# First full version of a raw Bass kernel for a pre-norm attention and binarized FFN block, with hand-written semaphores over 16 token groups

A Trainium2 kernel in raw Bass, reviewed for correctness before it was run.

## The reference

~~~python
import numpy as np
import jax
import jax.numpy as jnp
def _softmax(x, axis=-1):
    return jax.nn.softmax(x, axis=axis)
def _gelu(x):
    return jax.nn.gelu(x, approximate=True)
def _silu(x):
    return jax.nn.silu(x)
def _sigmoid(x):
    return jax.nn.sigmoid(x)
def _layernorm(x, axis=-1, eps=1e-05):
    m = jnp.mean(x, axis=axis, keepdims=True)
    v = jnp.var(x, axis=axis, keepdims=True)
    return (x - m) / jnp.sqrt(v + eps)
def _scatter_add(tgt, idx, src, axis=0):
    return tgt.at[idx].add(src)
def _segment_sum(src, seg, n):
    return jax.ops.segment_sum(src, seg, n)
kernel_name = 'mk_seq_preln_d1_jaxref_r8_22c363'
def setup_inputs(seed: int=0):
    np.random.seed(seed)
    _w = jnp.asarray
    def _L0_attn_setup():
        import jax, jax.numpy as jnp
        import numpy as np
        DIM = 128
        HEADS = 16
        DIM_HEAD = 64
        SOFTCLAMP = 50.0
        def _rmsnorm(x, w):
            eps = jnp.finfo(x.dtype).eps
            var = jnp.mean(jnp.square(x), axis=-1, keepdims=True)
            return x * jax.lax.rsqrt(var + eps) * w
        def _head_rmsnorm(x, gamma):
            norm = jnp.linalg.norm(x, axis=-1, keepdims=True)
            normed = x / jnp.maximum(norm, 1e-12)
            scale = (gamma + 1.0) * DIM_HEAD ** 0.5
            return normed * scale[None, :, None, :]
        key = jax.random.key(seed)
        ks = jax.random.split(key, 7)
        b, n = (4, 256)
        di = HEADS * DIM_HEAD
        s = 0.02
        return {'tokens': jax.random.normal(ks[0], (b, n, DIM), dtype=jnp.float32), 'norm_w': jnp.ones((DIM,), dtype=jnp.float32), 'Wq': jax.random.normal(ks[1], (DIM, di), dtype=jnp.float32) * s, 'Wkv': jax.random.normal(ks[2], (DIM, 2 * di), dtype=jnp.float32) * s, 'Wo': jax.random.normal(ks[3], (di, DIM), dtype=jnp.float32) * s, 'q_gamma': jnp.zeros((HEADS, DIM_HEAD), dtype=jnp.float32), 'k_gamma': jnp.zeros((HEADS, DIM_HEAD), dtype=jnp.float32)}
    _L0_attn_in = _L0_attn_setup()
    def _L0_ffn_setup():
        import jax, jax.numpy as jnp
        import numpy as np
        def _binarize(w):
            alpha = jax.lax.stop_gradient(jnp.mean(jnp.abs(w), axis=1, keepdims=True))
            bw = alpha * jnp.sign(w)
            return w + jax.lax.stop_gradient(bw - w)
        key = jax.random.key(seed)
        k1, k2, k3, k4, k5 = jax.random.split(key, 5)
        D, H = (128, 512)
        x = jax.random.normal(k1, (64, 196, D), dtype=jnp.float32)
        w1 = jax.random.normal(k2, (H, D), dtype=jnp.float32) * 0.02
        b1 = jax.random.normal(k3, (H,), dtype=jnp.float32) * 0.02
        w2 = jax.random.normal(k4, (D, H), dtype=jnp.float32) * 0.02
        b2 = jax.random.normal(k5, (D,), dtype=jnp.float32) * 0.02
        return {'x': x, 'w1': w1, 'b1': b1, 'w2': w2, 'b2': b2}
    _L0_ffn_in = _L0_ffn_setup()
    _d = {'L0_attn_tokens': _L0_attn_in['tokens'], 'L0_attn_norm_w': _L0_attn_in['norm_w'], 'L0_attn_Wq': _L0_attn_in['Wq'], 'L0_attn_Wkv': _L0_attn_in['Wkv'], 'L0_attn_Wo': _L0_attn_in['Wo'], 'L0_attn_q_gamma': _L0_attn_in['q_gamma'], 'L0_attn_k_gamma': _L0_attn_in['k_gamma'], 'L0_ffn_w1': _L0_ffn_in['w1'], 'L0_ffn_b1': _L0_ffn_in['b1'], 'L0_ffn_w2': _L0_ffn_in['w2'], 'L0_ffn_b2': _L0_ffn_in['b2']}
    _x0 = _d['L0_attn_tokens']
    _d['L0_attn_tokens'] = jax.random.normal(jax.random.fold_in(jax.random.key(seed), 1), (32, 256, 128), dtype=_x0.dtype)
    del _x0
    return _d
def reference(L0_attn_tokens, L0_attn_norm_w, L0_attn_Wq, L0_attn_Wkv, L0_attn_Wo, L0_attn_q_gamma, L0_attn_k_gamma, L0_ffn_w1, L0_ffn_b1, L0_ffn_w2, L0_ffn_b2):
    def _L0_attn_ref(tokens, norm_w, Wq, Wkv, Wo, q_gamma, k_gamma):
        import jax, jax.numpy as jnp
        import numpy as np
        DIM = 128
        HEADS = 16
        DIM_HEAD = 64
        SOFTCLAMP = 50.0
        def _rmsnorm(x, w):
            eps = jnp.finfo(x.dtype).eps
            var = jnp.mean(jnp.square(x), axis=-1, keepdims=True)
            return x * jax.lax.rsqrt(var + eps) * w
        def _head_rmsnorm(x, gamma):
            norm = jnp.linalg.norm(x, axis=-1, keepdims=True)
            normed = x / jnp.maximum(norm, 1e-12)
            scale = (gamma + 1.0) * DIM_HEAD ** 0.5
            return normed * scale[None, :, None, :]
        b, n, _ = tokens.shape
        x = _rmsnorm(tokens, norm_w)
        q = x @ Wq
        kv = x @ Wkv
        k, v = jnp.split(kv, 2, axis=-1)
        split = lambda t: t.reshape(b, n, HEADS, DIM_HEAD).transpose(0, 2, 1, 3)
        q, k, v = (split(q), split(k), split(v))
        q = _head_rmsnorm(q, q_gamma)
        k = _head_rmsnorm(k, k_gamma)
        sim = jnp.einsum('bhid,bhjd->bhij', q, k)
        sim = jnp.tanh(sim / SOFTCLAMP) * SOFTCLAMP
        sim = sim * DIM_HEAD ** (-0.5)
        attn = jax.nn.softmax(sim, axis=-1)
        out = jnp.einsum('bhij,bhjd->bhid', attn, v)
        out = out.transpose(0, 2, 1, 3).reshape(b, n, HEADS * DIM_HEAD)
        return out @ Wo
    def _L0_ffn_ref(x, w1, b1, w2, b2):
        import jax, jax.numpy as jnp
        import numpy as np
        def _binarize(w):
            alpha = jax.lax.stop_gradient(jnp.mean(jnp.abs(w), axis=1, keepdims=True))
            bw = alpha * jnp.sign(w)
            return w + jax.lax.stop_gradient(bw - w)
        bw1 = _binarize(w1)
        h = jnp.einsum('bsd,hd->bsh', x, bw1) + b1
        h = jax.nn.gelu(h, approximate=False)
        bw2 = _binarize(w2)
        out = jnp.einsum('bsh,dh->bsd', h, bw2) + b2
        return out
    x = L0_attn_tokens
    x = x + _L0_attn_ref(_layernorm(x, axis=-1), L0_attn_norm_w, L0_attn_Wq, L0_attn_Wkv, L0_attn_Wo, L0_attn_q_gamma, L0_attn_k_gamma)
    x = x + _L0_ffn_ref(_layernorm(x, axis=-1), L0_ffn_w1, L0_ffn_b1, L0_ffn_w2, L0_ffn_b2)
    return x
_drawn_inputs = setup_inputs
def setup_inputs(seed=0):
    import zlib
    import numpy as np
    out = dict(_drawn_inputs(seed))
    spreads = {'L0_attn_norm_w': (1.0, 0.6), 'L0_attn_q_gamma': (0.0, 0.8), 'L0_attn_k_gamma': (0.0, 0.8)}
    factors = {'L0_attn_Wq': 3.321,
     'L0_attn_Wkv': 2.939,
     'L0_attn_Wo': 2.93,
     'L0_ffn_b1': 8.0,
     'L0_ffn_b2': 2.775}
    for name, (base, spread) in spreads.items():
        noise = np.random.default_rng([zlib.crc32(name.encode()), seed]).standard_normal(out[name].shape)
        drawn = base * np.exp(spread * noise) if base else spread * noise
        out[name] = jnp.asarray(drawn.astype(out[name].dtype))
    for name, factor in factors.items():
        out[name] = (out[name] * factor).astype(out[name].dtype)
    return out
~~~

## The kernel

A first version; none has passed the check yet.

The kernel runs the block on groups of two sequences (512 tokens), software-pipelined: while group g goes through scores, softmax and values, group g+1 is normalised and projected and group g-1 gets its output projection and FFN. Small matmul jobs are numbered and alternate between two PSUM banks, with `work_full` and `work_taken` as the handshake. The q, k, v and first FFN matmuls use fp16 high/low splits. Reciprocal norms and softmax denominators are split into three bf16 parts and broadcast to head rows by selector matmuls. Tokens are prefetched two groups ahead into two `x_in` buffers, and dynamic loops cover groups 1 to 14.

~~~python
import concourse.bass as bass
from concourse import mybir
from contextlib import ExitStack
BATCH, SEQ, DIM = 32, 256, 128
HEADS, DH = 16, 64
HIDDEN = 512
P = 128
TOK = 2 * SEQ
GROUPS = BATCH * SEQ // TOK
NTT = TOK // P
PAIRS = HEADS // 2
INNER = HEADS * DH
QKT = 2 * PAIRS
HT = HIDDEN // P
VECS = 2 * PAIRS + HT + 2
KT = SEQ // P
WSCALE = 64.0
SOFTCLAMP = 50.0
LN_EPS = 1e-5
RMS_EPS = 1.1920928955078125e-07
NORM_FLOOR = 1e-12
PREP, FIN, NORM = "prep", "fin", "norm"
def _norm(j):
    return [(NORM, "nq", j), (NORM, "nk", j)]
def _jobs(group, kind, indices):
    return [(group, kind, i) for i in indices]
SLOTS = [
    (_norm(1), _jobs(PREP, "x", [0]), []),
    (_norm(2) + _jobs(FIN, "ob", range(8)) + _jobs(PREP, "qk", range(0, 4)) + _jobs(FIN, "wo", [0]), [], []),
    (_norm(3) + _jobs(PREP, "ss", [0]) + _jobs(FIN, "ta", [0]) + _jobs(PREP, "v", range(0, 4)), [], []),
    (_norm(4) + _jobs(PREP, "qk", range(4, 8)) + _jobs(FIN, "t2", [0]), [], []),
    (_norm(5) + _jobs(PREP, "ss", [1]) + _jobs(PREP, "v", range(4, 8)) + _jobs(FIN, "h", range(HT)), [], []),
    (_norm(6) + _jobs(PREP, "qk", range(8, 12)), _jobs(FIN, "y", [0]), []),
    (_norm(7) + _jobs(PREP, "ss", [2]) + _jobs(PREP, "qk", range(12, 16)) + _jobs(FIN, "ty", [0]), [],
     _jobs(PREP, "ss", [3])),
    ([], [(PREP, "nq", 0), (PREP, "nk", 0)], []),
]
FIRST = (_jobs(PREP, "x", [0])
         + [job for i in range(4) for job in _jobs(PREP, "qk", range(4 * i, 4 * i + 4))
            + _jobs(PREP, "v", range(2 * i, 2 * i + 2)) + _jobs(PREP, "ss", [i])]
         + [(PREP, "nq", 0), (PREP, "nk", 0)])
LAST = (_jobs(FIN, "ob", range(8)) + _jobs(FIN, "wo", [0]) + _jobs(FIN, "ta", [0]) + _jobs(FIN, "t2", [0])
        + _jobs(FIN, "h", range(HT)) + _jobs(FIN, "y", [0]) + _jobs(FIN, "ty", [0]))
def slot_jobs(slot, prep, fin):
    keep = {NORM: True, PREP: prep, FIN: fin}
    return [[job for job in part if keep[job[0]]] for part in SLOTS[slot]]
def iteration_jobs(prep, fin):
    return [job[1:] for s in range(PAIRS) for part in slot_jobs(s, prep, fin) for job in part]
FULL = iteration_jobs(True, True)
START0 = len(FIRST)
START1 = START0 + len(iteration_jobs(True, False))
def job_number(g, kind, i, prep=True, fin=True):
    at = iteration_jobs(prep, fin).index((kind, i))
    if isinstance(g, int) and g == 0:
        return START0 + at
    return (g - 1) * len(FULL) + (START1 + at)
START_LAST = START1 + (GROUPS - 2) * len(FULL) + len(iteration_jobs(False, True))
def build(nc, x, wq, wkv, wo, w1, w2, vectors, sel32, sel16, out):
    f32, f16, bf16 = mybir.dt.float32, mybir.dt.float16, mybir.dt.bfloat16
    ALU = mybir.AluOpType
    ACT = mybir.ActivationFunctionType
    AX = mybir.AxisListType
    x_g = x.rearrange("(g s) (t p) d -> g p s t d", s=2, p=P)
    out_g = out.rearrange("(g s) (t p) d -> g p s t d", s=2, p=P)
    with ExitStack() as ctx:
        def sb(name, shape, dt=f32):
            return ctx.enter_context(nc.sbuf_tensor(name, shape, dt))
        def sem(name):
            return ctx.enter_context(nc.semaphore(name))
        consts = sb("consts", [P, P + 4 * 32 + PAIRS * 32 + 2])
        ident = consts[:, 0:P]
        sum_sel = consts[:, P:P + 128].rearrange("p (i m) -> p i m", i=4)
        den_sel = consts[:, 2 * P:2 * P + PAIRS * 32].rearrange("p (j m) -> p j m", j=PAIRS)
        neg_mask = consts[:, 2 * P + PAIRS * 32:2 * P + PAIRS * 32 + 2]
        spread = sb("spread", [P, 2, QKT, P], bf16)
        w_hi = sb("w_hi", [P, 3 * INNER], f16)
        w_lo = sb("w_lo", [P, 3 * INNER], f16)
        wo_sb = sb("wo_sb", [P, PAIRS, DIM])
        sgn1T = sb("sgn1T", [P, HIDDEN], f16)
        sgn2T = sb("sgn2T", [P, HT, P])
        small = sb("small", [P, VECS + HT + 1])
        gq, gk = small[:, 0:PAIRS], small[:, PAIRS:2 * PAIRS]
        b1_sb = small[:, 2 * PAIRS:2 * PAIRS + HT]
        b2_sb, nw = small[:, VECS - 2:VECS - 1], small[:, VECS - 1:VECS]
        alpha1, alpha2 = small[:, VECS:VECS + HT], small[:, VECS + HT:VECS + HT + 1]
        minus_half = sb("minus_half", [P, TOK])
        x_in = [sb(f"x_in{b}", [P, NTT, DIM]) for b in range(2)]
        stat1 = sb("stat1", [P, NTT, 6])
        mom1 = sb("mom1", [P, NTT, 2])
        var1 = sb("var1", [P, NTT])
        rms1 = sb("rms1", [P, NTT])
        xn = sb("xn", [P, NTT, DIM])
        xT_hi = sb("xT_hi", [P, TOK], f16)
        xT_lo = sb("xT_lo", [P, TOK], f16)
        raw = sb("raw", [P, QKT, TOK])
        squares = sb("squares", [P, 4, TOK])
        sumsq = sb("sumsq", [P, TOK])
        rnorm = sb("rnorm", [P, TOK])
        part_n = sb("part_n", [P, TOK], bf16)
        rn3 = [sb(f"rn3_{b}", [P, TOK], bf16) for b in range(2)]
        v_sb = [sb(f"v_sb{b}", [P, NTT, INNER]) for b in range(2)]
        khat = [sb(f"khat{b}", [P, TOK]) for b in range(2)]
        qhat = [sb(f"qhat{b}", [P, 2, TOK]) for b in range(2)]
        probs = [[sb(f"probs{b}{e}", [P, 2 * KT * SEQ]) for e in range(2)] for b in range(2)]
        o_sb = sb("o_sb", [P, PAIRS, TOK])
        rden = sb("rden", [P, SEQ])
        part_d = sb("part_d", [P, SEQ], bf16)
        rd3 = sb("rd3", [P, SEQ], bf16)
        x_res = sb("x_res", [P, NTT, DIM])
        aT = sb("aT", [P, TOK])
        x1 = sb("x1", [P, NTT, DIM])
        stat2 = sb("stat2", [P, NTT, 6])
        mom2 = sb("mom2", [P, NTT, 2])
        var2 = sb("var2", [P, NTT])
        rstd2 = sb("rstd2", [P, NTT])
        xn2 = sb("xn2", [P, NTT, DIM])
        x2T_hi = sb("x2T_hi", [P, TOK], f16)
        x2T_lo = sb("x2T_lo", [P, TOK], f16)
        hid = sb("hid", [P, HT, TOK])
        yT = sb("yT", [P, TOK])
        out_sb = sb("out_sb", [P, NTT, DIM])
        score = ctx.enter_context(nc.psum_tensor("score", [P, 2, 2 * KT * SEQ], f32))
        work = ctx.enter_context(nc.psum_tensor("work", [P, 2, TOK], f32))
        o_ps = ctx.enter_context(nc.psum_tensor("o_ps", [P, TOK], f32))
        den_ps = ctx.enter_context(nc.psum_tensor("den_ps", [P, 2 * SEQ], f32))
        weights_loaded = sem("weights_loaded")
        setup_step = sem("setup_step")
        signs_turned = sem("signs_turned")
        x_loaded = sem("x_loaded")
        res_loaded = sem("res_loaded")
        stored = sem("stored")
        work_full = sem("work_full")
        work_taken = sem("work_taken")
        row_stats1 = sem("row_stats1")
        moments1 = sem("moments1")
        var1_ready = sem("var1_ready")
        rms1_ready = sem("rms1_ready")
        x_normed = sem("x_normed")
        squared = sem("squared")
        rnorm_ready = sem("rnorm_ready")
        rnorm_parts = sem("rnorm_parts")
        scores_full = sem("scores_full")
        scores_taken = sem("scores_taken")
        probs_ready = sem("probs_ready")
        pv_done = sem("pv_done")
        o_taken = sem("o_taken")
        rden_parts = sem("rden_parts")
        row_stats2 = sem("row_stats2")
        moments2 = sem("moments2")
        var2_ready = sem("var2_ready")
        rstd2_ready = sem("rstd2_ready")
        x1_normed = sem("x1_normed")
        gelu_done = sem("gelu_done")
        halves_ready = sem("halves_ready")
        x_high = sem("x_high")
        x1_high = sem("x1_high")
        block = ctx.enter_context(nc.Block())
        SETUP_STEPS = 17
        def run(eng, first, iteration, last):
            first()
            iteration(0, 0, True, False)
            with eng.Fori(0, (GROUPS - 2) // 2) as k:
                iteration(k * 2 + 1, 1, True, True)
                iteration(k * 2 + 2, 0, True, True)
            iteration(GROUPS - 1, 1, False, True)
            last()
        @block.sync
        def _(sp):
            flat = raw[:, :, :].rearrange("p t n -> p (t n)")
            sp.dma_start(x_in[0][:, :, :].rearrange("p (s t) d -> p s t d", s=2), x_g[0]).then_inc(x_loaded, 16)
            for dst, src in (
                (small[:, 0:VECS], vectors),
                (flat[:, 0:INNER], wq),
                (flat[:, INNER:3 * INNER], wkv),
                (flat[:, 3 * INNER:3 * INNER + HIDDEN].rearrange("p (t d) -> p t d", t=HT),
                 w1.rearrange("(t p) d -> p t d", p=P)),
                (flat[:, 3 * INNER + HIDDEN:3 * INNER + 2 * HIDDEN], w2),
                (consts[:, :], sel32),
                (spread[:, :, :, :].rearrange("p a t m -> p (a t m)"), sel16),
                (wo_sb[:, :, :], wo.rearrange("(j p) d -> p j d", p=P)),
            ):
                sp.dma_start(dst, src).then_inc(weights_loaded, 16)
            def load_x(g, b):
                sp.dma_start(x_in[b][:, :, :].rearrange("p (s t) d -> p s t d", s=2), x_g[g]).then_inc(x_loaded, 16)
            def first():
                load_x(1, 1)
            def store(g):
                sp.dma_start(out_g[g], out_sb[:, :, :].rearrange("p (s t) d -> p s t d", s=2)).then_inc(stored, 16)
            def iteration(g, b, prep, fin):
                if fin:
                    if not (isinstance(g, int) and g == 1):
                        sp.wait_ge(x1_normed, g * NTT - NTT)
                    sp.dma_start(x_res[:, :, :].rearrange("p (s t) d -> p s t d", s=2), x_g[g - 1])\
                        .then_inc(res_loaded, 16)
                if prep and not (isinstance(g, int) and g == GROUPS - 2):
                    sp.wait_ge(x_normed, g * NTT + NTT)
                    load_x(g + 2, b)
                if fin:
                    sp.wait_ge(work_taken, job_number(g, "ty", 0, prep, fin) + 1)
                    store(g - 1)
            first()
            iteration(0, 0, True, False)
            with sp.Fori(0, (GROUPS - 4) // 2) as k:
                iteration(k * 2 + 1, 1, True, True)
                iteration(k * 2 + 2, 0, True, True)
            iteration(GROUPS - 3, 1, True, True)
            iteration(GROUPS - 2, 0, True, True)
            iteration(GROUPS - 1, 1, False, True)
            sp.wait_ge(x1_normed, (GROUPS - 1) * NTT)
            sp.dma_start(x_res[:, :, :].rearrange("p (s t) d -> p s t d", s=2), x_g[GROUPS - 1])\
                .then_inc(res_loaded, 16)
            sp.wait_ge(work_taken, START_LAST + len(LAST))
            store(GROUPS - 1)
            sp.wait_ge(stored, 16 * GROUPS)
        @block.gpsimd
        def _(pool):
            pool.memset(minus_half[:, :], -0.5).then_inc(halves_ready, 1)
            pool.wait_ge(halves_ready, 1)
            def ln1_power(n):
                pool.wait_ge(var1_ready, n + 1)
                nc.gpsimd.tensor_tensor(rms1[:, :], var1[:, :], minus_half[:, 0:NTT], ALU.pow).then_inc(rms1_ready, 1)
            def norm_power(n, last_ss):
                pool.wait_ge(work_taken, last_ss + 1)
                if not (isinstance(n, int) and n == 0):
                    pool.wait_ge(rnorm_parts, n * 5)
                nc.gpsimd.tensor_tensor(rnorm[:, :], sumsq[:, :], minus_half[:, :], ALU.pow).then_inc(rnorm_ready, 1)
            def ln2_power(n):
                pool.wait_ge(var2_ready, n + 1)
                nc.gpsimd.tensor_tensor(rstd2[:, :], var2[:, :], minus_half[:, 0:NTT], ALU.pow).then_inc(rstd2_ready, 1)
            def first():
                ln1_power(0)
                norm_power(0, FIRST.index((PREP, "ss", 3)))
            def iteration(g, b, prep, fin):
                if prep:
                    ln1_power(g + 1)
                if fin:
                    ln2_power(g - 1)
                if prep:
                    norm_power(g + 1, job_number(g, "ss", 3, prep, fin))
            def last():
                ln2_power(GROUPS - 1)
            run(pool, first, iteration, last)
        @block.scalar
        def _(act):
            def square(n, tiles, taken, ss_before):
                if ss_before is not None:
                    act.wait_ge(work_full, ss_before + 1)
                for t in tiles:
                    act.wait_ge(work_taken, taken(t) + 1)
                    nc.scalar.activation(squares[:, t % 4, :], raw[:, t, :], ACT.Square).then_inc(squared, 1)
            def gelu(n, last_h):
                act.wait_ge(work_taken, last_h + 1)
                nc.scalar.activation(hid[:, :, :], hid[:, :, :], ACT.Gelu).then_inc(gelu_done, 1)
            def first():
                for i in range(4):
                    square(0, range(4 * i, 4 * i + 4), lambda t: FIRST.index((PREP, "qk", t)),
                           FIRST.index((PREP, "ss", i - 1)) if i else None)
            def iteration(g, b, prep, fin):
                def number(kind, i):
                    return job_number(g, kind, i, prep, fin)
                for j in range(PAIRS):
                    tiles = [i for part in slot_jobs(j, prep, fin) for _, kind, i in part if kind == "qk"]
                    if tiles:
                        i = tiles[0] // 4
                        square(g + 1, tiles, lambda t: number("qk", t), number("ss", i - 1) if i else None)
                    for e in range(2):
                        act.wait_ge(scores_full, g * (2 * PAIRS) + (2 * j + e + 1))
                        if not (isinstance(g, int) and g == 0 and j < 2):
                            act.wait_ge(pv_done, g * PAIRS + (j - 1))
                        nc.scalar.activation(probs[j % 2][e][:, :], score[:, e, :], ACT.Tanh,
                                             scale=1.0 / SOFTCLAMP).then_inc(scores_taken, 1)
                    for e in range(2):
                        act.wait_ge(scores_taken, g * (2 * PAIRS) + (2 * j + e + 1))
                        nc.scalar.activation(probs[j % 2][e][:, :], probs[j % 2][e][:, :], ACT.Exp,
                                             scale=SOFTCLAMP * DH ** -0.5).then_inc(probs_ready, 1)
                    if fin and j == 4:
                        gelu(g - 1, number("h", HT - 1))
            def last():
                gelu(GROUPS - 1, START_LAST + LAST.index((FIN, "h", HT - 1)))
            run(act, first, iteration, last)
        @block.tensor
        def _(pe):
            pe.wait_ge(setup_step, SETUP_STEPS)
            flat = raw[:, :, :].rearrange("p t n -> p (t n)")
            for t in range(HT):
                nc.tensor.transpose(work[:, 0, t * P:(t + 1) * P],
                                    flat[:, 3 * INNER + t * P:3 * INNER + (t + 1) * P], ident)
            for t in range(HT):
                last_turn = nc.tensor.transpose(work[:, 1, t * P:(t + 1) * P],
                                                flat[:, 3 * INNER + HIDDEN + t * P:3 * INNER + HIDDEN + (t + 1) * P],
                                                ident)
            last_turn.then_inc(signs_turned, 1)
            pe.wait_ge(setup_step, SETUP_STEPS + 2)
            def job(n, b, kind, i, group, parity):
                bank = work[:, b, :]
                if not (isinstance(n, int) and n < 2):
                    pe.wait_ge(work_taken, n - 1)
                if kind == "x":
                    pe.wait_ge(x_normed, group * NTT + NTT)
                    for t in range(NTT):
                        mm = nc.tensor.transpose(bank[:, t * P:(t + 1) * P], xn[:, t, :], ident)
                elif kind == "qk":
                    pe.wait_ge(work_taken, x_of(n, i, group) + 1)
                    col = (i % 2) * INNER + (i // 2) * P
                    for s, (w, xt) in enumerate(((w_hi, xT_hi), (w_hi, xT_lo), (w_lo, xT_hi))):
                        mm = nc.tensor.matmul(bank, w[:, col:col + P], xt[:, :], start=(s == 0), stop=(s == 2))
                elif kind == "v":
                    pe.wait_ge(work_taken, x_of(n, i, group) + 1)
                    t, c = i // 2, 2 * INNER + (i % 2) * TOK
                    for s, (xt, w) in enumerate(((xT_hi, w_hi), (xT_lo, w_hi), (xT_hi, w_lo))):
                        mm = nc.tensor.matmul(bank, xt[:, t * P:(t + 1) * P], w[:, c:c + TOK],
                                              start=(s == 0), stop=(s == 2))
                elif kind == "ss":
                    pe.wait_ge(squared, group * QKT + (4 * i + 4))
                    for c in range(4):
                        mm = nc.tensor.matmul(bank[32 * c:32 * c + 32, :], sum_sel[:, i, :], squares[:, c, :],
                                              start=True, stop=True)
                elif kind in ("nq", "nk"):
                    pe.wait_ge(rnorm_parts, group * 5 + 5)
                    mm = nc.tensor.matmul(bank, spread[:, 0, 2 * i + (kind == "nk"), :], rn3[parity][:, :],
                                          start=True, stop=True)
                elif kind == "ob":
                    pe.wait_ge(rden_parts, group * 6 + 6)
                    for s in range(2):
                        mm = nc.tensor.matmul(bank[:, s * SEQ:(s + 1) * SEQ], spread[:, 1, 2 * i + s, :], rd3[:, :],
                                              start=True, stop=True)
                elif kind == "wo":
                    pe.wait_ge(work_taken, ob_of(n) + 1)
                    for j in range(PAIRS):
                        mm = nc.tensor.matmul(bank, wo_sb[:, j, :], o_sb[:, j, :], start=(j == 0),
                                              stop=(j == PAIRS - 1))
                elif kind == "ta":
                    pe.wait_ge(work_taken, of(n, "wo", 0) + 1)
                    for t in range(NTT):
                        mm = nc.tensor.transpose(bank[:, t * P:(t + 1) * P], aT[:, t * P:(t + 1) * P], ident)
                elif kind == "t2":
                    pe.wait_ge(x1_normed, group * NTT + NTT)
                    for t in range(NTT):
                        mm = nc.tensor.transpose(bank[:, t * P:(t + 1) * P], xn2[:, t, :], ident)
                elif kind == "h":
                    pe.wait_ge(work_taken, of(n, "t2", 0) + 1)
                    for s, xt in enumerate((x2T_hi, x2T_lo)):
                        mm = nc.tensor.matmul(bank, sgn1T[:, i * P:(i + 1) * P], xt[:, :], start=(s == 0),
                                              stop=(s == 1))
                elif kind == "y":
                    pe.wait_ge(gelu_done, group + 1)
                    for t in range(HT):
                        mm = nc.tensor.matmul(bank, sgn2T[:, t, :], hid[:, t, :], start=(t == 0), stop=(t == HT - 1))
                elif kind == "ty":
                    pe.wait_ge(work_taken, of(n, "y", 0) + 1)
                    for t in range(NTT):
                        mm = nc.tensor.transpose(bank[:, t * P:(t + 1) * P], yT[:, t * P:(t + 1) * P], ident)
                mm.then_inc(work_full, 1)
            numbers = {}
            def of(n, kind, i):
                return numbers["of"](kind, i)
            def x_of(n, i, group):
                return of(n, "x", 0)
            def ob_of(n):
                return of(n, "ob", PAIRS - 1)
            def scores(g, j, prep, fin):
                if j == 0:
                    n = FIRST.index((PREP, "nk", 0)) if isinstance(g, int) and g == 0 \
                        else job_number_before(g)
                else:
                    n = job_number(g, "nk", j, prep, fin)
                pe.wait_ge(work_taken, n + 1)
                for e in range(2):
                    if not (isinstance(g, int) and g == 0 and j == 0):
                        pe.wait_ge(scores_taken, g * (2 * PAIRS) + (2 * j + e - 1))
                    for s in range(2):
                        for kt in range(KT):
                            c = (s * KT + kt) * SEQ
                            mm = nc.tensor.matmul(score[:, e, c:c + SEQ],
                                                  khat[j % 2][:, s * SEQ + kt * P:s * SEQ + (kt + 1) * P],
                                                  qhat[j % 2][:, e, s * SEQ:(s + 1) * SEQ], start=True, stop=True)
                    mm.then_inc(scores_full, 1)
            def values(g, j, parity):
                pe.wait_ge(probs_ready, g * (2 * PAIRS) + (2 * j + 2))
                if not (isinstance(g, int) and g == 0 and j == 0):
                    pe.wait_ge(o_taken, g * PAIRS + j)
                if j == 0 and not (isinstance(g, int) and g == 0):
                    pe.wait_ge(rden_parts, g * 6 - 5)
                for s in range(2):
                    for kt in range(KT):
                        c = (s * KT + kt) * SEQ
                        for e in range(2):
                            nc.tensor.matmul(o_ps[e * DH:(e + 1) * DH, s * SEQ:(s + 1) * SEQ],
                                             v_sb[parity][:, s * KT + kt, (2 * j + e) * DH:(2 * j + e + 1) * DH],
                                             probs[j % 2][e][:, c:c + SEQ], start=(kt == 0), stop=(kt == KT - 1))
                for kt in range(KT):
                    for s in range(2):
                        c = (s * KT + kt) * SEQ
                        for e in range(2):
                            q = 32 * (2 * e + s)
                            mm = nc.tensor.matmul(den_ps[q:q + 32, 0:SEQ], den_sel[:, j, :],
                                                  probs[j % 2][e][:, c:c + SEQ], start=(j == 0 and kt == 0),
                                                  stop=(j == PAIRS - 1 and kt == KT - 1))
                mm.then_inc(pv_done, 1)
            def job_number_before(g):
                if isinstance(g, int) and g == 1:
                    return job_number(0, "nk", 0, True, False)
                return job_number(g - 1, "nk", 0)
            def first():
                numbers["of"] = lambda kind, i: FIRST.index((PREP, kind, i))
                for n, (_, kind, i) in enumerate(FIRST):
                    job(n, n % 2, kind, i, 0, 0)
            def iteration(g, b, prep, fin):
                numbers["of"] = lambda kind, i: job_number(g, kind, i, prep, fin)
                start = START0 if isinstance(g, int) and g == 0 else START1 + (b == 0) * len(FULL)
                def jobs(part):
                    for kind_of, kind, i in part:
                        at = iteration_jobs(prep, fin).index((kind, i))
                        group = {NORM: g, PREP: g + 1, FIN: g - 1}[kind_of]
                        parity = b if kind_of == NORM else 1 - b
                        job(job_number(g, kind, i, prep, fin), (start + at) % 2, kind, i, group, parity)
                for j in range(PAIRS):
                    before, between, behind = slot_jobs(j, prep, fin)
                    jobs(before)
                    scores(g, j, prep, fin)
                    jobs(between)
                    if j:
                        values(g, j - 1, b)
                    elif not (isinstance(g, int) and g == 0):
                        values(g - 1, PAIRS - 1, 1 - b)
                    jobs(behind)
            def last():
                values(GROUPS - 1, PAIRS - 1, 1)
                numbers["of"] = lambda kind, i: START_LAST + LAST.index((FIN, kind, i))
                for n, (_, kind, i) in enumerate(LAST):
                    job(START_LAST + n, (START_LAST + n) % 2, kind, i, GROUPS - 1, 0)
            run(pe, first, iteration, last)
        @block.vector
        def _(dve):
            flat = raw[:, :, :].rearrange("p t n -> p (t n)")
            w_raw = flat[:, 0:3 * INNER]
            w1_raw = flat[:, 3 * INNER:3 * INNER + HIDDEN]
            w2_raw = flat[:, 3 * INNER + HIDDEN:3 * INNER + 2 * HIDDEN]
            neg1 = squares[:, 0, 0:HIDDEN]
            neg2 = squares[:, 1, 0:HIDDEN]
            dve.wait_ge(weights_loaded, 16 * 8)
            step = [0]
            def done(instruction):
                step[0] += 1
                instruction.then_inc(setup_step, 1)
            done(nc.vector.tensor_scalar(w_raw, w_raw, nw, WSCALE, ALU.mult, ALU.mult))
            done(nc.vector.tensor_scalar(gq, gq, 1.0, DH ** 0.5, ALU.add, ALU.mult))
            done(nc.vector.tensor_scalar(gk, gk, 1.0, DH ** 0.5, ALU.add, ALU.mult))
            done(nc.vector.tensor_reduce(alpha1, w1_raw.rearrange("p (t d) -> p t d", t=HT), AX.X, ALU.add,
                                         apply_absolute_value=True))
            done(nc.vector.tensor_reduce(alpha2, w2_raw, AX.X, ALU.add, apply_absolute_value=True))
            done(nc.vector.tensor_scalar(neg1, w1_raw, 0.0, None, ALU.is_lt))
            done(nc.vector.tensor_scalar(neg2, w2_raw, 0.0, None, ALU.is_lt))
            dve.wait_ge(setup_step, 7)
            done(nc.vector.tensor_copy(w_hi[:, :], w_raw))
            done(nc.vector.tensor_scalar(alpha1, alpha1, 1.0 / DIM, None, ALU.mult))
            done(nc.vector.tensor_scalar(alpha2, alpha2, 1.0 / HIDDEN, None, ALU.mult))
            done(nc.vector.scalar_tensor_tensor(w1_raw, w1_raw, 0.0, neg1, ALU.is_gt, ALU.subtract))
            done(nc.vector.scalar_tensor_tensor(w2_raw, w2_raw, 0.0, neg2, ALU.is_gt, ALU.subtract))
            for b in range(2):
                done(nc.vector.memset(qhat[b][DH:P, 0, :], 0.0))
                done(nc.vector.memset(qhat[b][0:DH, 1, :], 0.0))
            dve.wait_ge(setup_step, 8)
            done(nc.vector.tensor_tensor(w_lo[:, :], w_raw, w_hi[:, :], ALU.subtract))
            assert step[0] == SETUP_STEPS
            dve.wait_ge(signs_turned, 1)
            done(nc.vector.tensor_copy(sgn1T[:, :], work[:, 0, :]))
            done(nc.vector.tensor_copy(sgn2T[:, :, :].rearrange("p t m -> p (t m)"), work[:, 1, :]))
            dve.wait_ge(setup_step, step[0])
            def ln1_stats(n, parity):
                dve.wait_ge(x_loaded, n * 16 + 16)
                for t in range(NTT):
                    nc.vector.bn_stats(stat1[:, t, :], x_in[parity][:, t, :]).then_inc(row_stats1, 1)
                dve.wait_ge(row_stats1, n * NTT + NTT)
                for t in range(NTT):
                    nc.vector.bn_aggr(mom1[:, t, :], stat1[:, t, :]).then_inc(moments1, 1)
                dve.wait_ge(moments1, n * NTT + NTT)
                nc.vector.tensor_scalar(var1[:, :], mom1[:, :, 1], 1.0 + RMS_EPS, RMS_EPS * LN_EPS,
                                        ALU.mult, ALU.add).then_inc(var1_ready, 1)
            def ln1_apply(n, parity):
                dve.wait_ge(rms1_ready, n + 1)
                for t in range(NTT):
                    nc.vector.tensor_scalar(xn[:, t, :], x_in[parity][:, t, :], mom1[:, t, 0:1], rms1[:, t:t + 1],
                                            ALU.subtract, ALU.mult).then_inc(x_normed, 1)
            def split3(target, part, rows, counter, base, at):
                dve.wait_ge(counter, base + at)
                nc.vector.tensor_copy(part, rows).then_inc(counter, 1)
                dve.wait_ge(counter, base + (at + 1))
                nc.vector.scalar_tensor_tensor(rows, part, neg_mask[:, 0:1], rows, ALU.mult, ALU.add)\
                    .then_inc(counter, 1)
                dve.wait_ge(counter, base + (at + 2))
                nc.vector.tensor_copy(part, rows).then_inc(counter, 1)
                dve.wait_ge(counter, base + (at + 3))
                nc.vector.scalar_tensor_tensor(rows, part, neg_mask[:, 1:2], rows, ALU.mult, ALU.add)\
                    .then_inc(counter, 1)
                dve.wait_ge(counter, base + (at + 4))
                nc.vector.tensor_copy(target, rows).then_inc(counter, 1)
            def norm_parts(n, parity):
                dve.wait_ge(rnorm_ready, n + 1)
                split3(rn3[parity][:, :], part_n[:, :], rnorm[:, :], rnorm_parts, n * 5, 0)
            def denominators(n):
                dve.wait_ge(pv_done, n * PAIRS + PAIRS)
                nc.vector.reciprocal(rden[:, :], den_ps[:, 0:SEQ]).then_inc(rden_parts, 1)
                split3(rd3[:, :], part_d[:, :], rden[:, :], rden_parts, n * 6, 1)
            def take(n, b, kind, i, group, parity):
                bank = work[:, b, :]
                dve.wait_ge(work_full, n + 1)
                if kind in ("x", "t2"):
                    hi, lo = (xT_hi, xT_lo) if kind == "x" else (x2T_hi, x2T_lo)
                    high_ready = x_high if kind == "x" else x1_high
                    nc.vector.tensor_copy(hi[:, :], bank).then_inc(high_ready, 1)
                    dve.wait_ge(high_ready, group + 1)
                    last = nc.vector.tensor_tensor(lo[:, :], bank, hi[:, :], ALU.subtract)
                elif kind == "qk":
                    last = nc.vector.tensor_copy(raw[:, i, :], bank)
                elif kind == "v":
                    t, c = i // 2, (i % 2) * TOK
                    last = nc.vector.tensor_scalar(v_sb[parity][:, t, c:c + TOK], bank, 1.0 / WSCALE, None, ALU.mult)
                elif kind == "ss":
                    floor = (NORM_FLOOR * WSCALE) ** 2
                    if i == 0:
                        if not (isinstance(group, int) and group == 0):
                            dve.wait_ge(rnorm_ready, group)
                        last = nc.vector.tensor_scalar(sumsq[:, :], bank, floor, None, ALU.max)
                    else:
                        last = nc.vector.scalar_tensor_tensor(sumsq[:, :], bank, floor, sumsq[:, :], ALU.max, ALU.max)
                elif kind == "nk":
                    last = nc.vector.scalar_tensor_tensor(khat[i % 2][:, :], bank, gk[:, i:i + 1], raw[:, 2 * i + 1, :],
                                                          ALU.mult, ALU.mult)
                elif kind == "nq":
                    for e in range(2):
                        h = slice(e * DH, (e + 1) * DH)
                        last = nc.vector.scalar_tensor_tensor(qhat[i % 2][h, e, :], bank[h, :], gq[h, i:i + 1],
                                                              raw[h, 2 * i, :], ALU.mult, ALU.mult)
                elif kind == "ob":
                    last = nc.vector.tensor_tensor(o_sb[:, i, :], o_sb[:, i, :], bank, ALU.mult)
                elif kind == "wo":
                    last = nc.vector.tensor_copy(aT[:, :], bank)
                elif kind == "ta":
                    dve.wait_ge(res_loaded, group * 16 + 16)
                    last = nc.vector.tensor_tensor(x1[:, :, :].rearrange("p t d -> p (t d)"), bank,
                                                   x_res[:, :, :].rearrange("p t d -> p (t d)"), ALU.add)
                elif kind == "h":
                    last = nc.vector.tensor_scalar(hid[:, i, :], bank, alpha1[:, i:i + 1], b1_sb[:, i:i + 1],
                                                   ALU.mult, ALU.add)
                elif kind == "y":
                    last = nc.vector.tensor_scalar(yT[:, :], bank, alpha2, b2_sb, ALU.mult, ALU.add)
                elif kind == "ty":
                    if not (isinstance(group, int) and group == 0):
                        dve.wait_ge(stored, group * 16)
                    last = nc.vector.tensor_tensor(out_sb[:, :, :].rearrange("p t d -> p (t d)"), bank,
                                                   x1[:, :, :].rearrange("p t d -> p (t d)"), ALU.add)
                last.then_inc(work_taken, 1)
                if kind == "ta":
                    ln2(n, group)
                if kind == "ss" and i == 3:
                    norm_parts(group, parity)
            def ln2(n, group):
                dve.wait_ge(work_taken, n + 1)
                for t in range(NTT):
                    nc.vector.bn_stats(stat2[:, t, :], x1[:, t, :]).then_inc(row_stats2, 1)
                dve.wait_ge(row_stats2, group * NTT + NTT)
                for t in range(NTT):
                    nc.vector.bn_aggr(mom2[:, t, :], stat2[:, t, :]).then_inc(moments2, 1)
                dve.wait_ge(moments2, group * NTT + NTT)
                nc.vector.tensor_scalar(var2[:, :], mom2[:, :, 1], LN_EPS, None, ALU.add).then_inc(var2_ready, 1)
            def ln2_apply(group):
                dve.wait_ge(rstd2_ready, group + 1)
                for t in range(NTT):
                    nc.vector.tensor_scalar(xn2[:, t, :], x1[:, t, :], mom2[:, t, 0:1], rstd2[:, t:t + 1],
                                            ALU.subtract, ALU.mult).then_inc(x1_normed, 1)
            def take_o(g, j):
                dve.wait_ge(pv_done, g * PAIRS + (j + 1))
                nc.vector.tensor_copy(o_sb[:, j, :], o_ps[:, :]).then_inc(o_taken, 1)
            def first():
                ln1_stats(0, 0)
                ln1_apply(0, 0)
                for n, (_, kind, i) in enumerate(FIRST):
                    take(n, n % 2, kind, i, 0, 0)
            def iteration(g, b, prep, fin):
                start = START0 if isinstance(g, int) and g == 0 else START1 + (b == 0) * len(FULL)
                def takes(part):
                    for kind_of, kind, i in part:
                        if kind == "t2":
                            ln2_apply(g - 1)
                        at = iteration_jobs(prep, fin).index((kind, i))
                        group = {NORM: g, PREP: g + 1, FIN: g - 1}[kind_of]
                        parity = b if kind_of == NORM else 1 - b
                        take(job_number(g, kind, i, prep, fin), (start + at) % 2, kind, i, group, parity)
                for j in range(PAIRS):
                    before, between, behind = slot_jobs(j, prep, fin)
                    if j == 0 and prep:
                        ln1_stats(g + 1, 1 - b)
                    takes(before)
                    if j == 0 and prep:
                        ln1_apply(g + 1, 1 - b)
                    takes(between)
                    if j:
                        take_o(g, j - 1)
                    elif not (isinstance(g, int) and g == 0):
                        take_o(g - 1, PAIRS - 1)
                        denominators(g - 1)
                    takes(behind)
            def last():
                take_o(GROUPS - 1, PAIRS - 1)
                denominators(GROUPS - 1)
                for n, (_, kind, i) in enumerate(LAST):
                    if kind == "t2":
                        ln2_apply(GROUPS - 1)
                    take(START_LAST + n, (START_LAST + n) % 2, kind, i, GROUPS - 1, 0)
            run(dve, first, iteration, last)
def constants():
    import numpy as np
    s32 = np.zeros((P, P + 128 + PAIRS * 32 + 2), np.float32)
    s32[:, 0:P] = np.eye(P)
    for i in range(4):
        for k in range(4):
            for e in range(2):
                s32[e * DH:(e + 1) * DH, P + i * 32 + 8 * k + 2 * i + e] = 1.0
    for j in range(PAIRS):
        s32[:, 2 * P + 32 * j + j:2 * P + 32 * j + 32:8] = 1.0
    block = (np.arange(P) // 8) % 4
    s32[:, -2] = -1.0 * (block >= 1)
    s32[:, -1] = -1.0 * (block >= 2)
    s16 = np.zeros((P, 2, QKT, P), np.float32)
    for k in range(3):
        for e in range(2):
            cols = slice(e * DH, (e + 1) * DH)
            for t in range(QKT):
                s16[32 * (t % 4) + 8 * k + 2 * (t // 4) + e, 0, t, cols] = 1.0
            for j in range(PAIRS):
                for s in range(2):
                    s16[32 * (2 * e + s) + 8 * k + j, 1, 2 * j + s, cols] = 1.0
    return s32, s16.reshape(P, -1)
def vectors_by_partition(norm_w, q_gamma, k_gamma, b1, b2):
    import numpy as np
    return np.ascontiguousarray(np.concatenate([
        q_gamma.reshape(PAIRS, P).T, k_gamma.reshape(PAIRS, P).T, b1.reshape(HT, P).T,
        b2.reshape(P, 1), norm_w.reshape(P, 1)], axis=1))
def kernel(L0_attn_tokens, L0_attn_norm_w, L0_attn_Wq, L0_attn_Wkv, L0_attn_Wo, L0_attn_q_gamma, L0_attn_k_gamma,
           L0_ffn_w1, L0_ffn_b1, L0_ffn_w2, L0_ffn_b2):
    import numpy as _np
    import ml_dtypes as _ml
    import concourse.bacc as _bacc
    from concourse import mybir as _mybir
    from concourse.bass_utils import run_bass_kernel_spmd as _run
    nc = _bacc.Bacc("TRN2", target_bir_lowering=False, num_devices=1)
    s32, s16 = constants()
    small = [_np.asarray(a) for a in (L0_attn_norm_w, L0_attn_q_gamma, L0_attn_k_gamma, L0_ffn_b1, L0_ffn_b2)]
    given = {
        "tokens": L0_attn_tokens, "Wq": L0_attn_Wq, "Wkv": L0_attn_Wkv, "Wo": L0_attn_Wo,
        "w1": L0_ffn_w1, "w2": L0_ffn_w2, "vectors": vectors_by_partition(*small),
        "sel32": s32, "sel16": s16.astype(_ml.bfloat16),
    }
    arrays, args = {}, []
    for name, a in given.items():
        a = _np.ascontiguousarray(a)
        arrays[f"in_{name}_dram"] = a
        args.append(nc.dram_tensor(f"in_{name}_dram", a.shape, _mybir.dt.from_np(a.dtype), kind="ExternalInput").ap())
    out = nc.dram_tensor("out_dram", (BATCH, SEQ, DIM), _mybir.dt.float32, kind="ExternalOutput").ap()
    build(nc, *args, out)
    r = _run(nc, [arrays], core_ids=[0])
    return r.results[0]["out_dram"]
~~~

## The check

The check is the build for the chip, then a run in the instruction-level simulator with its race detector on. The run must end, and the outputs must be finite and agree with the reference within bounds. The ways it can end:

A. it passes
B. a data race: two accesses to the same memory (SBUF, PSUM or DRAM) that nothing orders, a PSUM bank conflict among them
C. a semaphore race: a wait that different increments can meet, or an increment or clear that is not ordered with a wait and can change what the wait sees
D. deadlock or hang: instructions wait on each other for ever, whether the build finds the cycle, the simulator stops, or the run times out
E. NaN or inf turns up in an output or on the way
F. wrong values: finite, but they differ from the reference by more than the check allows
G. a read of memory that was never written or still holds another tile's data, or an access out of bounds
H. the build refuses the kernel: no space, an operand or instruction that the hardware rules do not allow, or a check of the builder such as low-precision accumulation
I. the chip stops the program with an error

## The review, before the run

**Space.** SBUF comes to about 186 KiB per partition. PSUM is `score` 4 banks, `work` 2, `o_ps` 1 and `den_ps` 1, which is exactly 8.

**Job numbers.** `FIRST` has 31 jobs, the prep-only iteration 45, `FULL` 62, the fin-only iteration 31 and `LAST` 17, so START0=31, START1=76 and START_LAST=975. Since 62 is even, `(start + at) % 2` matches the job's parity on every trip. At g=1 inside the loop, `job_number_before` gives -62+76+61=75, which is `nk 0` of iteration 0.

**Work banks.** `pe.wait_ge(work_taken, n - 1)` frees bank n%2, and DVE waits `work_full >= n+1`. The sign transposes are fenced by `SETUP_STEPS + 2` = 19. Safe.

**Scores and probs.** `scores_taken >= 16g+2j+e-1` is the tanh of the previous pair. `pv_done >= 8g+j-1` covers the `probs` slot used two pairs earlier. Safe.

**o_ps, den_ps.** `o_taken` guards `o_ps`. `rden_parts >= 6g-5` holds back the next `start` until the reciprocal has read `den_ps`. The o_ps groups for s=0 close before s=1 starts, and e and (e,s) lie in separate quadrants. Safe.

**Raw tiles.** Slots 1, 3, 5 and 6 overwrite pairs 0–1, 2–3, 4–5 and 6–7 after those pairs have been normed. ACT's squares are read by `ss` before reuse. `khat` and `qhat` reuse is ordered by `work_full` of the later norm job. `v_sb` and `rn3` alternate by group parity. Safe.

**Same-engine hazards.** `split3`, the high/low split, both layer norms and the setup steps wait on their own counters.

**Progress.** ss3 sits behind `values(5)`, after ACT can square tiles 12–15. Gelu ends slot 4 before `y` in slot 5. The SP loop of 6 trips plus 13, 14, 15 never loads past group 15. No cycle found.

**Numerics.** `v*(1+RMS_EPS)+RMS_EPS*LN_EPS` is the exact composition of the two norms. WSCALE cancels in q and k and is undone in v. The softmax exponent is at most 6.25, so no max is needed. Selector rows agree: `32*(t%4)+8k+2*(t//4)+e` and `32*(2e+s)+8k+j`. The zero halves of `qhat` are memset. No uninitialised read found.

**DMA semaphores.** `weights_loaded` has eight transfers in flight, but the only wait is for all 128. `res_loaded` and `stored` each have one transfer in flight, because the next issue follows a consumer that waited for the last. `x_loaded` is different. SP issues `x_g[0]` into `x_in[0]`, then the weights, then `load_x(1, 1)` with no wait, and both add 16 to `x_loaded`.

DVE's `dve.wait_ge(x_loaded, n * 16 + 16)` with n=0 asks for 16 of a possible 32. Nothing orders group 1's increments after that wait or after group 0's. By count alone, group 1's 16, or a mix of engine completions from both, can meet it while group 0 is still landing.

The shape recurs in the pipeline. `load_x(g + 2, b)` waits only for `x_normed >= 4g+4`, which proves group g was consumed and says nothing about load g+1. So loads g+1 and g+2 may both be open when DVE waits for `16(g+2)`. For n=0 the weight wait comes in between.

The Trainium skill's page "DMA: Bandwidth & Descriptors" says that one queue does not order completions and that in-flight transfers sharing a semaphore can satisfy each other's waits. It asks for one semaphore per in-flight slot; here two slots share one. This is the place that deserves the least trust. Whether the detector takes transfers of one queue as ordered is the open question.

**Builder risk.** Matmul outputs start at partition 96 in `ss` and the denominators; the skill lists 96 as a legal start. GpSimd `ALU.pow`, positional `tensor_reduce` arguments and many register-valued waits rest on the library.

Chances: A 33, B 4, C 42, D 3, E 1, F 4, G 2, H 10, I 1.

Forecast: C

## The result

The version failed with a semaphore race.

~~~text
SemaphoreRace: DVE (I-3482) waits for semaphore $103 x_loaded >= 32, which can be met by SP (I-61) (incremented it to 32) and also by SP (I-63) (incremented it to 48): on hardware the wait may pass after either.
~~~

## The repair

A later version passed the same check. Against the failing version:

~~~diff
--- before.py
+++ after.py
@@ -13,6 +13,7 @@
 QKT = 2 * PAIRS
 HT = HIDDEN // P
 VECS = 2 * PAIRS + HT + 2
+MOM, STEPS = 4, 8
 KT = SEQ // P
 WSCALE = 64.0
 SOFTCLAMP = 50.0
@@ -84,10 +85,10 @@
         b2_sb, nw = small[:, VECS - 2:VECS - 1], small[:, VECS - 1:VECS]
         alpha1, alpha2 = small[:, VECS:VECS + HT], small[:, VECS + HT:VECS + HT + 1]
         minus_half = sb("minus_half", [P, TOK])
+        quarter = sb("quarter", [P, 2, NTT])
         x_in = [sb(f"x_in{b}", [P, NTT, DIM]) for b in range(2)]
         stat1 = sb("stat1", [P, NTT, 6])
-        mom1 = sb("mom1", [P, NTT, 2])
-        var1 = sb("var1", [P, NTT])
+        mom1 = sb("mom1", [P, MOM, NTT])
         rms1 = sb("rms1", [P, NTT])
         xn = sb("xn", [P, NTT, DIM])
         xT_hi = sb("xT_hi", [P, TOK], f16)
@@ -110,8 +111,7 @@
         aT = sb("aT", [P, TOK])
         x1 = sb("x1", [P, NTT, DIM])
         stat2 = sb("stat2", [P, NTT, 6])
-        mom2 = sb("mom2", [P, NTT, 2])
-        var2 = sb("var2", [P, NTT])
+        mom2 = sb("mom2", [P, MOM, NTT])
         rstd2 = sb("rstd2", [P, NTT])
         xn2 = sb("xn2", [P, NTT, DIM])
         x2T_hi = sb("x2T_hi", [P, TOK], f16)
@@ -126,14 +126,13 @@
         weights_loaded = sem("weights_loaded")
         setup_step = sem("setup_step")
         signs_turned = sem("signs_turned")
-        x_loaded = sem("x_loaded")
+        x_loaded = [sem(f"x_loaded{b}") for b in range(2)]
         res_loaded = sem("res_loaded")
         stored = sem("stored")
         work_full = sem("work_full")
         work_taken = sem("work_taken")
         row_stats1 = sem("row_stats1")
         moments1 = sem("moments1")
-        var1_ready = sem("var1_ready")
         rms1_ready = sem("rms1_ready")
         x_normed = sem("x_normed")
         squared = sem("squared")
@@ -147,7 +146,6 @@
         rden_parts = sem("rden_parts")
         row_stats2 = sem("row_stats2")
         moments2 = sem("moments2")
-        var2_ready = sem("var2_ready")
         rstd2_ready = sem("rstd2_ready")
         x1_normed = sem("x1_normed")
         gelu_done = sem("gelu_done")
@@ -167,7 +165,7 @@
         @block.sync
         def _(sp):
             flat = raw[:, :, :].rearrange("p t n -> p (t n)")
-            sp.dma_start(x_in[0][:, :, :].rearrange("p (s t) d -> p s t d", s=2), x_g[0]).then_inc(x_loaded, 16)
+            sp.dma_start(x_in[0][:, :, :].rearrange("p (s t) d -> p s t d", s=2), x_g[0]).then_inc(x_loaded[0], 16)
             for dst, src in (
                 (small[:, 0:VECS], vectors),
                 (flat[:, 0:INNER], wq),
@@ -181,7 +179,8 @@
             ):
                 sp.dma_start(dst, src).then_inc(weights_loaded, 16)
             def load_x(g, b):
-                sp.dma_start(x_in[b][:, :, :].rearrange("p (s t) d -> p s t d", s=2), x_g[g]).then_inc(x_loaded, 16)
+                sp.dma_start(x_in[b][:, :, :].rearrange("p (s t) d -> p s t d", s=2), x_g[g])\
+                    .then_inc(x_loaded[b], 16)
             def first():
                 load_x(1, 1)
             def store(g):
@@ -215,18 +214,36 @@
         @block.gpsimd
         def _(pool):
             pool.memset(minus_half[:, :], -0.5).then_inc(halves_ready, 1)
-            pool.wait_ge(halves_ready, 1)
+            pool.memset(quarter[:, 0, :], 0.25 * (1.0 + RMS_EPS)).then_inc(halves_ready, 1)
+            pool.memset(quarter[:, 1, :], 0.25).then_inc(halves_ready, 1)
+            pool.wait_ge(halves_ready, 3)
+            def row_power(n, stat, mom, scaled, eps, row_stats, steps, ready, result):
+                mean, diff, dev, var = (mom[:, i, :] for i in range(MOM))
+                fourth = quarter[:, 0 if scaled != 1.0 else 1, :]
+                tt, ts = nc.gpsimd.tensor_tensor, nc.gpsimd.tensor_scalar
+                pool.wait_ge(row_stats, n * NTT + NTT)
+                tt(mean, stat[:, :, 1], stat[:, :, 4], ALU.add).then_inc(steps, 1)
+                tt(diff, stat[:, :, 1], stat[:, :, 4], ALU.subtract).then_inc(steps, 1)
+                tt(dev, stat[:, :, 2], stat[:, :, 5], ALU.add).then_inc(steps, 1)
+                pool.wait_ge(steps, n * STEPS + 3)
+                tt(diff, diff, diff, ALU.mult).then_inc(steps, 1)
+                ts(mean, mean, 0.5, None, ALU.mult).then_inc(steps, 1)
+                ts(dev, dev, scaled / DIM, eps, ALU.mult, ALU.add).then_inc(steps, 1)
+                pool.wait_ge(steps, n * STEPS + 6)
+                tt(diff, diff, fourth, ALU.mult).then_inc(steps, 1)
+                pool.wait_ge(steps, n * STEPS + 7)
+                tt(var, dev, diff, ALU.add).then_inc(steps, 1)
+                pool.wait_ge(steps, n * STEPS + 8)
+                tt(result, var, minus_half[:, 0:NTT], ALU.pow).then_inc(ready, 1)
             def ln1_power(n):
-                pool.wait_ge(var1_ready, n + 1)
-                nc.gpsimd.tensor_tensor(rms1[:, :], var1[:, :], minus_half[:, 0:NTT], ALU.pow).then_inc(rms1_ready, 1)
+                row_power(n, stat1, mom1, 1.0 + RMS_EPS, RMS_EPS * LN_EPS, row_stats1, moments1, rms1_ready, rms1[:, :])
             def norm_power(n, last_ss):
                 pool.wait_ge(work_taken, last_ss + 1)
                 if not (isinstance(n, int) and n == 0):
                     pool.wait_ge(rnorm_parts, n * 5)
                 nc.gpsimd.tensor_tensor(rnorm[:, :], sumsq[:, :], minus_half[:, :], ALU.pow).then_inc(rnorm_ready, 1)
             def ln2_power(n):
-                pool.wait_ge(var2_ready, n + 1)
-                nc.gpsimd.tensor_tensor(rstd2[:, :], var2[:, :], minus_half[:, 0:NTT], ALU.pow).then_inc(rstd2_ready, 1)
+                row_power(n, stat2, mom2, 1.0, LN_EPS, row_stats2, moments2, rstd2_ready, rstd2[:, :])
             def first():
                 ln1_power(0)
                 norm_power(0, FIRST.index((PREP, "ss", 3)))
@@ -468,19 +485,13 @@
             done(nc.vector.tensor_copy(sgn2T[:, :, :].rearrange("p t m -> p (t m)"), work[:, 1, :]))
             dve.wait_ge(setup_step, step[0])
             def ln1_stats(n, parity):
-                dve.wait_ge(x_loaded, n * 16 + 16)
+                dve.wait_ge(x_loaded[parity], n * 8 + (16 - 8 * parity))
                 for t in range(NTT):
                     nc.vector.bn_stats(stat1[:, t, :], x_in[parity][:, t, :]).then_inc(row_stats1, 1)
-                dve.wait_ge(row_stats1, n * NTT + NTT)
-                for t in range(NTT):
-                    nc.vector.bn_aggr(mom1[:, t, :], stat1[:, t, :]).then_inc(moments1, 1)
-                dve.wait_ge(moments1, n * NTT + NTT)
-                nc.vector.tensor_scalar(var1[:, :], mom1[:, :, 1], 1.0 + RMS_EPS, RMS_EPS * LN_EPS,
-                                        ALU.mult, ALU.add).then_inc(var1_ready, 1)
             def ln1_apply(n, parity):
                 dve.wait_ge(rms1_ready, n + 1)
                 for t in range(NTT):
-                    nc.vector.tensor_scalar(xn[:, t, :], x_in[parity][:, t, :], mom1[:, t, 0:1], rms1[:, t:t + 1],
+                    nc.vector.tensor_scalar(xn[:, t, :], x_in[parity][:, t, :], mom1[:, 0, t:t + 1], rms1[:, t:t + 1],
                                             ALU.subtract, ALU.mult).then_inc(x_normed, 1)
             def split3(target, part, rows, counter, base, at):
                 dve.wait_ge(counter, base + at)
@@ -559,15 +570,10 @@
                 dve.wait_ge(work_taken, n + 1)
                 for t in range(NTT):
                     nc.vector.bn_stats(stat2[:, t, :], x1[:, t, :]).then_inc(row_stats2, 1)
-                dve.wait_ge(row_stats2, group * NTT + NTT)
-                for t in range(NTT):
-                    nc.vector.bn_aggr(mom2[:, t, :], stat2[:, t, :]).then_inc(moments2, 1)
-                dve.wait_ge(moments2, group * NTT + NTT)
-                nc.vector.tensor_scalar(var2[:, :], mom2[:, :, 1], LN_EPS, None, ALU.add).then_inc(var2_ready, 1)
             def ln2_apply(group):
                 dve.wait_ge(rstd2_ready, group + 1)
                 for t in range(NTT):
-                    nc.vector.tensor_scalar(xn2[:, t, :], x1[:, t, :], mom2[:, t, 0:1], rstd2[:, t:t + 1],
+                    nc.vector.tensor_scalar(xn2[:, t, :], x1[:, t, :], mom2[:, 0, t:t + 1], rstd2[:, t:t + 1],
                                             ALU.subtract, ALU.mult).then_inc(x1_normed, 1)
             def take_o(g, j):
                 dve.wait_ge(pv_done, g * PAIRS + (j + 1))
~~~

## Which parts matter

Each of these was run through the same check:

- only the part of the repair at lines 483 to 570 (from `nc.vector.tensor_scalar(xn[:, t, :], x_in[parity][:, t, :], mom1[:, t,`) of the failing version: was refused by the build ("IndexError: slice (Some(2), Some(3), None) for dimension 2 is out of range [0, 2] for [128, 4, 2] /   line 606, in _: run(dve, first, iteration, last) /   line 160, in run: first()")

## Why

The fault is one semaphore for two token buffers that load ahead of each other. Both `x_g[0]` and every `load_x(g, b)` end in `.then_inc(x_loaded, 16)`, whichever `x_in[b]` they fill. DVE waits with `dve.wait_ge(x_loaded, n * 16 + 16)`.

The message can be counted out. A threshold of 32 needs n = 1, and `ln1_stats(g + 1, 1 - b)` gives n = 1 only for g = 0. So this is the wait in `iteration(0, 0, True, False)`.

In SP code order the load of `x_g[0]` brings `x_loaded` to 16, `load_x(1, 1)` to 32, and `load_x(2, 0)` in SP's iteration 0 to 48. These last two match the two increments in the message.

What holds back `load_x(2, 0)` is `sp.wait_ge(x_normed, g * NTT + NTT)`, which is 4 for g = 0. DVE produces those four increments in `ln1_apply(0, 0)` inside `first()`. It then works through the 31 jobs of `FIRST`, and only afterwards reaches the wait for 32.

So group 2's load may be issued, and may finish, before that wait passes. Nothing in SP orders it after load 1: `x_normed >= 4` proves that group 0 was consumed, not that group 1 has arrived. Increments of load 2 can therefore fill the count in place of those of load 1.

By the same reading every wait from n = 1 to n = 14 has at least two candidates, loads n and n+1. The wait for n = 15 asks for 256, which all sixteen loads are needed to reach. The printed message names only n = 1.

Four places in the repair remove this:
- `x_loaded = [sem(f"x_loaded{b}") for b in range(2)]`
- the first load's `.then_inc(x_loaded[0], 16)`
- `.then_inc(x_loaded[b], 16)` in `load_x`
- `dve.wait_ge(x_loaded[parity], n * 8 + (16 - 8 * parity))`

The thresholds are right: n = 0, 2, 4 give 16, 32, 48 on semaphore 0, and n = 1, 3, 5 give 16, 32, 48 on semaphore 1.

The next load on the same semaphore is group n+2. It waits for `x_normed >= 4n+4`, which DVE raises only after passing the wait for group n. Each semaphore then has at most one load in flight, and each wait has one increment that can meet it. This is a cure, not a way to quiet the check, because the value now stands for the buffer that DVE is about to read.

The rest of the diff changes where the layer-norm moments are computed. `bn_aggr`, `var1`, `var2`, `var1_ready` and `var2_ready` go; `moments1` and `moments2` stay and now count the steps of `row_power`. `row_power` on GpSimd combines the `bn_stats` output instead, and `mom1` and `mom2` change shape to `[P, MOM, NTT]`. None of these lines touches `x_loaded`.

The one part that was run, lines 483 to 570, holds only some of those moment changes and leaves the `x_loaded` wait as it was. It was refused because `mom1[:, 0, t:t + 1]` with t = 2 runs outside the old `[128, 4, 2]` tensor. That shows the part needs the new `mom1` shape. It says nothing about the race.

A smaller repair is the four places above, with the old `bn_aggr` path kept: not run. Whether that version would pass, or whether the old moment path hides a further failure, is not settled. It is also not settled why the message names the wait for 32 and not the wait for 16.

## On a chip

It could do harm: the Trainium skill's page "DMA: Bandwidth & Descriptors" says that two DMAs in flight on one semaphore can satisfy each other's waits, with stale partitions seen on trn2. Here `bn_stats` would read an `x_in` buffer that has not fully landed, and outputs would be wrong without an error. By the code each load is issued well before its wait, so it would take a very late load; no chip run is shown.

## The review in hindsight

The review chose C and named `x_loaded`. The deciding step was asking what `load_x(g + 2, b)` really waits for: "which proves group g was consumed and says nothing about load g+1". Its general line, "loads g+1 and g+2 may both be open when DVE waits for `16(g+2)`", gives the message's 32 for g = 0.

It led with the wait for 16 (n = 0), where loads 0 and 1 are issued with no wait between them. The tool named the next wait instead, the one it listed as a recurrence. That is a difference of place, not of cause.

It kept 33 for a pass, and named as the open question whether the detector takes transfers of one queue as ordered. The message answers that for this pair: both increments come from SP, and the wait was still refused.

Its separate clearance of `weights_loaded`, `res_loaded` and `stored` fits the later version, which passed with those three unchanged.

## What to carry to other kernels

For every DMA semaphore, count how many transfers may be in flight when each wait stands open. If a later load can be issued before an earlier load's wait has passed, and nothing orders it after the earlier load has arrived, a running total on one semaphore can be ambiguous, even when one engine issues both. Give each rotating buffer its own semaphore, and check that the next load into that buffer is issued only after the consumer passed the previous wait and finished reading the buffer. Where the only wait on a shared semaphore is for the full sum of its transfers, as with `weights_loaded` in the version that passed, the count is not ambiguous in this way.
